# A change to a kernel

A Trainium2 kernel in raw Bass. Each change is traced through the code before it is run; then its result is given, and at the end why.

## The inputs

From the reference program:

~~~python
kernel_name = 'mk_adj_resnorm_d2_adj_r2_2b12ed'
_drawn_inputs = setup_inputs
def setup_inputs(seed: int=0):
    np.random.seed(seed)
    _w = jnp.asarray
    def _rec_inputs():
        import jax
        import jax.numpy as jnp
        _gk = jax.random.key(seed)
        x = -0.000929 + 1 * jax.random.normal(jax.random.fold_in(_gk, 1), (2048, 128), jnp.float32)
        _w = (1.0 + jnp.arange(2048, dtype=jnp.float32)) ** (-0.5)
        _w = _w / _w.mean()
        _pij = jnp.clip(0.000976562 * _w[:, None] * _w[None, :], 0.0, 1.0)
        _a = jax.random.uniform(jax.random.fold_in(_gk, 2), (2048, 2048)) < _pij
        _a = jnp.logical_or(_a, jnp.eye(2048, dtype=bool))
        _af = _a.astype(jnp.float32)
        _af = _af * jax.random.uniform(jax.random.fold_in(_gk, 3), (2048, 2048), jnp.float32, 0.05, 1)
        adj = _af
        return (x, adj)
    x, adj = _rec_inputs()
    def _L0_gnn_setup():
        import jax, jax.numpy as jnp
        import numpy as np
        N = 4096
        D = 128
        key = jax.random.key(seed)
        kx, ka, kw1, kw2 = jax.random.split(key, 4)
        x = jax.random.normal(kx, (N, D), dtype=jnp.float32)
        A = jax.random.uniform(ka, (N, N), dtype=jnp.float32)
        s = 0.05
        W1 = jax.random.normal(kw1, (D, D), dtype=jnp.float32) * s
        b1 = jnp.zeros((D,), dtype=jnp.float32)
        W2 = jax.random.normal(kw2, (D, D), dtype=jnp.float32) * s
        b2 = jnp.zeros((D,), dtype=jnp.float32)
        return {'x': x, 'A': A, 'W1': W1, 'b1': b1, 'W2': W2, 'b2': b2}
    _L0_gnn_all = _L0_gnn_setup()
    _L0_gnn_in = {k: v for k, v in _L0_gnn_all.items() if k in ('W1', 'b1', 'W2', 'b2')}
    del _L0_gnn_all
    def _L1_gnn_setup():
        import jax, jax.numpy as jnp
        import numpy as np
        N = 4096
        F_IN = 128
        FILTERS = 128
        EDGE_PROB = 0.004
        key = jax.random.key(seed)
        k_x, k_a, k_w1, k_w2, k_w3 = jax.random.split(key, 5)
        x = jax.random.normal(k_x, (N, F_IN), dtype=jnp.float32)
        A = (jax.random.uniform(k_a, (N, N)) < EDGE_PROB).astype(jnp.float32)
        scale = 1.0 / np.sqrt(F_IN)
        W1 = jax.random.normal(k_w1, (F_IN, FILTERS), dtype=jnp.float32) * scale
        W2 = jax.random.normal(k_w2, (F_IN, FILTERS), dtype=jnp.float32) * scale
        W3 = jax.random.normal(k_w3, (F_IN, FILTERS), dtype=jnp.float32) * scale
        return {'x': x, 'A': A, 'W1': W1, 'W2': W2, 'W3': W3}
    _L1_gnn_all = _L1_gnn_setup()
    _L1_gnn_in = {k: v for k, v in _L1_gnn_all.items() if k in ('W1', 'W2', 'W3')}
    del _L1_gnn_all
    return {'x': x, 'adj': adj, 'L0_gnn_W1': _L0_gnn_in['W1'], 'L0_gnn_b1': _L0_gnn_in['b1'], 'L0_gnn_W2': _L0_gnn_in['W2'], 'L0_gnn_b2': _L0_gnn_in['b2'], 'L1_gnn_W1': _L1_gnn_in['W1'], 'L1_gnn_W2': _L1_gnn_in['W2'], 'L1_gnn_W3': _L1_gnn_in['W3']}
def setup_inputs(seed=0):
    import zlib
    import numpy as np
    out = dict(_drawn_inputs(seed))
    spreads = {'L0_gnn_b1': (0.0, 0.1), 'L0_gnn_b2': (0.0, 0.1)}
    factors = {}
    for name, (base, spread) in spreads.items():
        noise = np.random.default_rng([zlib.crc32(name.encode()), seed]).standard_normal(out[name].shape)
        drawn = base * np.exp(spread * noise) if base else spread * noise
        out[name] = jnp.asarray(drawn.astype(out[name].dtype))
    for name, factor in factors.items():
        out[name] = (out[name] * factor).astype(out[name].dtype)
    return out
~~~

## The kernel

This version passes the check below. Lines that stand in the diff are not repeated here, as marked.

~~~python
from contextlib import ExitStack
import concourse.bass as bass
from concourse import mybir
P = 128
N = 2048
D = 128
TILES = N // P
CHUNK = 512
CHUNKS = N // CHUNK
TPC = CHUNK // P
GROUPS = 4
STREAMED = TILES // GROUPS - 1
BLOCKS = GROUPS * STREAMED
RING = 4
HOPS = 5
NORMED = (1, 4)
# ... lines 17 to 24 stand in the diff
ACT = mybir.ActivationFunctionType
# ... lines 26 to 44 stand in the diff
        if at in after:
            steps.append(after[at])
    return steps
STEPS = all_steps()
def streamed(k):
    return k % (STREAMED + 1) != STREAMED
# ... lines 51 to 71 stand in the diff
            for n in shape[1:]:
                size *= n
            place[0] += (size + 31) // 32 * 32
            return nc.alloc_sbuf_tensor_at(name, shape, dt, offset=at)
        def psum(name, shape, dt=F32):
            return ctx.enter_context(nc.psum_tensor(name, shape, dt))
# ... lines 78 to 85 stand in the diff
        ring_high = sb("ring_high", [P, RING, CHUNK], F32R)
        ring_low = sb("ring_low", [P, RING, CHUNK], F32R)
        operand_high = sb("operand_high", [P, 2, TILES, D], F32R)
        operand_low = sb("operand_low", [P, 2, TILES, D], F32R)
# ... lines 90 to 98 stand in the diff
        variance = sb("variance", [P, TPC])
        neg_mean = sb("neg_mean", [P, TPC])
        exponent = sb("exponent", [P, TPC])
        rstd = sb("rstd", [P, TPC])
        shift = sb("shift", [P, TPC])
        filters = psum("filters", [P, CHUNKS, CHUNK])
        pair = psum("pair", [P, 2, CHUNK])
        turned = psum("turned", [P, TPC, D])
# ... lines 107 to 121 stand in the diff
        low_used = sem("low_used")
        resident_high_ready = sem("resident_high_ready")
        resident_low_ready = sem("resident_low_ready")
        lift_high_ready = sem("lift_high_ready")
        lift_low_ready = sem("lift_low_ready")
        chunk_summed = sem("chunk_summed")
        chunk_evacuated = sem("chunk_evacuated")
        post_multiplied = sem("post_multiplied")
        operand_high_ready = sem("operand_high_ready")
        operand_low_ready = sem("operand_low_ready")
        residual_added = sem("residual_added")
        stats_ready = sem("stats_ready")
        moments_ready = sem("moments_ready")
        variance_ready = sem("variance_ready")
        exponent_ready = sem("exponent_ready")
# ... lines 137 to 142 stand in the diff
        last_hop_groups = [slice(c * TPC, (c + 1) * TPC) for c in range(CHUNKS - 1)]
        last_hop_groups += [slice(t, t + half_tiles) for t in range(TILES - TPC, TILES, half_tiles)]
        last_banks = [weighted, turned]
        whole_groups = len(NORMED) * CHUNKS - 1
        def sums_of(hop, c):
            if hop in (0, 1, 4):
                return filters[:, c, :]
            if hop == 2:
                return filters[:, 3, :] if c == 2 else pair[:, c % 3, :]
            return pair[:, (c + 1) % 2, :]
        def operands(hop, c):
# ... lines 154 to 195 stand in the diff
        def _(pool):
            nc.gpsimd.memset(ident[:], 0.0).then_inc(ident_zero, 1)
            pool.wait_ge(ident_zero, 1)
            nc.gpsimd.affine_select(out=ident[:], in_=ident[:], compare_op=ALU.not_equal, fill=1.0, base=0,
                                    pattern=[[-1, P]], channel_multiplier=1).then_inc(ident_ready, 1)
            nc.gpsimd.memset(exponent[:], -0.5).then_inc(exponent_ready, 1)
            pool.wait_ge(exponent_ready, 1)
            def root(n, part):
                pool.wait_ge(variance_ready, n + 1)
                nc.gpsimd.tensor_tensor(rstd[:, part], variance[:, part], exponent[:, part], ALU.pow
# ... lines 206 to 233 stand in the diff
                elif hop == 2:
                    pe.wait_ge(residual_added, CHUNKS)
            def post(hop, c):
                pe.wait_ge(chunk_evacuated, hop * CHUNKS + c + 1)
                if (hop, c) == (1, 0):
                    pe.wait_ge(ident_ready, 1)
                elif (hop, c) == (3, 0):
                    pe.wait_ge(layer_1_in, 16)
                elif (hop, c) == (0, 0):
                    pe.wait_ge(layer_0_in, 16)
                bank_free(hop, c)
                for t in range(TPC):
                    tile = chunk_t[:, t * P:(t + 1) * P]
                    if hop in (0, 3):
                        w = V3 if hop else W2
                        last = nc.tensor.matmul(weighted[:, t, :], tile, par[:, w:w + D], start=True, stop=True)
                    else:
                        last = nc.tensor.transpose(turned[:, t, :], tile, ident[:])
                last.then_inc(post_multiplied, 1)
# ... lines 253 to 263 stand in the diff
                    first, last = k == 0 and hop != 4, k == TILES - 1
                if i < STREAMED:
                    a_high, a_low = ring_high[:, n % RING, :], ring_low[:, n % RING, :]
                    pe.wait_ge(high_ready, n + 1)
                else:
                    a_high, a_low = resident_high[:, c, j, :], resident_low[:, c, j, :]
                    if hop == 0:
                        pe.wait_ge(resident_high_ready, c * GROUPS + j + 1)
                nc.tensor.matmul(bank, y_low, a_high, start=first, stop=False)
                used = nc.tensor.matmul(bank, y_high, a_high, start=False, stop=False)
                if i < STREAMED:
                    used.then_inc(high_used, 1)
                    pe.wait_ge(low_ready, n + 1)
                elif hop == 0:
                    pe.wait_ge(resident_low_ready, c * GROUPS + j + 1)
                used = nc.tensor.matmul(bank, y_high, a_low, start=False, stop=last)
                if i < STREAMED:
                    used.then_inc(low_used, 1)
                if k == TILES - 1:
                    used.then_inc(chunk_summed, 1)
            pe.wait_ge(warm_ready, 1)
            for _ in range(WARM):
                nc.tensor.matmul(turned[:, 0, :], chunk_t[:, 0:P], chunk_t[:, 0:P], start=True, stop=True)
            n = 0
            for at, (hop, c, k) in enumerate(STEPS):
                for h in range(HOPS):
                    for chunk in range(CHUNKS):
                        if (h, chunk) != (HOPS - 1, CHUNKS - 1) and post_step(h, chunk) == at:
# ... lines 292 to 300 stand in the diff
                    pe.wait_ge(operand_low_ready, operands(hop - 1, k // TPC))
                tile_products(hop, c, k, n)
                n += streamed(k)
            pe.wait_ge(residual_added, residuals(HOPS - 1, CHUNKS - 2))
            for half in range(HALVES):
                pe.wait_ge(chunk_evacuated, HOPS * CHUNKS + half)
                for t in range(half_tiles):
                    k = half * half_tiles + t
                    last = nc.tensor.transpose(last_banks[half][:, t, :], chunk_t[:, k * P:(k + 1) * P], ident[:])
                last.then_inc(post_multiplied, 1)
# ... lines 311 to 333 stand in the diff
                    source = turned[:] if hop == 2 else weighted[:]
# ... lines 335 to 361 stand in the diff
            n = 0
            for hop, c, k in STEPS:
# ... lines 364 to 374 stand in the diff
                        act.wait_ge(high_used, n - RING + 1)
                        act.wait_ge(low_ready, n - RING + 1)
                    if k == WIDE:
                        act.wait_ge(chunk_summed, hop * CHUNKS + c + 1)
                        source = sums_of(hop, c)
                    else:
                        if hop == 0:
                            act.wait_ge(adj_in[c][j * STREAMED + i], 16)
                        source = adj[:, c, j * STREAMED + i, :]
                    nc.scalar.activation(ring_high[:, n % RING, :], source, ACT.Copy).then_inc(high_ready, 1)
                    n += 1
                elif hop == 0:
                    act.wait_ge(resident_in[c][j], 16)
                    nc.scalar.activation(resident_high[:, c, j, :], resident_raw[:, c, j, :], ACT.Copy
                                         ).then_inc(resident_high_ready, 1)
            for n in range(ITEMS, ITEMS + OVERHANG):
                visits(n)
            act.wait_ge(chunk_summed, HOPS * CHUNKS)
            act.wait_ge(post_multiplied, HOPS * CHUNKS - 1)
            for half in range(HALVES):
                part = slice(half * half_tiles * P, (half + 1) * half_tiles * P)
                nc.scalar.activation(chunk_t[:, part], filters[:, CHUNKS - 1, part], ACT.Copy, scale=1.0 / 3.0
                                     ).then_inc(chunk_evacuated, 1)
        @block.vector
        def _(dve):
# ... lines 400 to 416 stand in the diff
                dve.wait_ge(moments_ready, n + 1)
                if n:
                    dve.wait_ge(shift_ready, min(n, whole_groups))
                part = slice(at, at + count)
                nc.vector.tensor_scalar(neg_mean[:, part], moments[:, part, 0], -1.0, None, ALU.mult)
                nc.vector.tensor_scalar(variance[:, part], moments[:, part, 1], EPS, None, ALU.add
                                        ).then_inc(variance_ready, 1)
            def operand_tiles(hop, c):
                part = slice(c * TPC, (c + 1) * TPC)
                dve.wait_ge(operand_high_ready, operands(hop, c))
                high, low = operand_high[:, (hop + 1) % 2, part, :], operand_low[:, (hop + 1) % 2, part, :]
# ... lines 428 to 438 stand in the diff
                        residual(hop, c)
# ... lines 440 to 452 stand in the diff
            n = 0
            for hop, c, k in STEPS:
# ... lines 455 to 466 stand in the diff
                        dve.wait_ge(low_used, n - RING + 1)
                    dve.wait_ge(high_ready, n + 1)
                    source = sums_of(hop, c) if k == WIDE else adj[:, c, j * STREAMED + i, :]
                    nc.vector.tensor_tensor(ring_low[:, n % RING, :], source, ring_high[:, n % RING, :].bitcast(F32),
                                            ALU.subtract).then_inc(low_ready, 1)
                    n += 1
                elif hop == 0:
                    dve.wait_ge(resident_high_ready, c * GROUPS + j + 1)
                    nc.vector.tensor_tensor(resident_low[:, c, j, :], resident_raw[:, c, j, :],
                                            resident_high[:, c, j, :].bitcast(F32), ALU.subtract
                                            ).then_inc(resident_low_ready, 1)
            for n in range(ITEMS, ITEMS + OVERHANG):
                visits(n)
            groups = [range(t.start, t.stop) for t in last_hop_groups[-HALVES:]]
            for half, tiles in enumerate(groups):
                part = nodes[:, tiles.start:tiles.stop, :]
                dve.wait_ge(post_multiplied, HOPS * CHUNKS + half)
# ... lines 484 to 499 stand in the diff
    from concourse.bass_utils import run_bass_kernel_spmd
# ... lines 501 to 511 stand in the diff
    ins = [nc.dram_tensor(name, a.shape, F32, kind="ExternalInput").ap() for name, a in arrays.items()]
    out_rows = nc.dram_tensor("out_rows", (P, TILES, D), F32, kind="ExternalOutput").ap()
    graph_layers(nc, *ins, out_rows)
    r = run_bass_kernel_spmd(nc, [arrays], core_ids=[0])
    return np.asarray(r.results[0]["out_rows"]).transpose(1, 0, 2).reshape(N, D)
~~~

## The check

Each version is built for the chip and then run in the instruction-level simulator with its race detector on. The run must end, and the outputs must be finite and agree with the reference within bounds. A version can fail by a data race, a semaphore race, a deadlock, NaN or inf, wrong values, a read of memory that it has not written, or a refusal by the build. The simulator fills memory that was never written with NaN and refuses most reads of bytes that still belong to an earlier tile.

## Change 1, to the kernel above

~~~diff
--- before.py
+++ after.py
@@ -17,8 +17,10 @@
 HALVES = 2
 EPS = 1e-5
 WIDE = TILES
+LIFTS = {0: 0, 2: 1, 3: 2}
 X_GROUPS = ((0, 1), (1, 4), (4, 8), (8, 12), (12, 16))
-WARM = 9
+WARM = 7
+IN_FLIGHT = 16
 F32 = mybir.dt.float32
 F32R = mybir.dt.float32r
 ALU = mybir.AluOpType
@@ -26,19 +28,20 @@
 W2, B1, B2 = 0, D, D + 1
 V3 = B2 + 1
 PARAMS = V3 + D
+AHEAD = {1: 6, 2: 12}
+WIDE_AFTER = {(0, 1): 9, (2, 0): 9, (2, 1): 11}
 def tile_order(hop):
-    if hop != 2:
-        return [(hop, c, k) for c in range(CHUNKS) for k in range(TILES)]
-    early = TILES - TPC
-    order = [(hop, c, k) for c in (0, 1) for k in range(early)]
-    order += [(hop, c, k) for c in (0, 1) for k in range(early, TILES)]
-    return order + [(hop, c, k) for c in (2, 3) for k in range(TILES)]
-def wide_after(hop, c):
-    return {(2, 0): 9, (2, 1): 11}.get((hop, c), 7)
+    last = [(hop, c, k) for c in (2, 3) for k in range(TILES)]
+    if hop == 0:
+        return [(hop, c, g + t) for g in range(0, TILES, TPC) for c in (0, 1) for t in range(TPC)] + last
+    early, ahead = TILES - TPC, AHEAD.get(hop, 0)
+    order = [(hop, 0, k) for k in range(early)] + [(hop, 1, k) for k in range(ahead)]
+    order += [(hop, 0, k) for k in range(early, TILES)] + [(hop, 1, k) for k in range(ahead, TILES)]
+    return order + last
 def all_steps():
     order = [step for hop in range(HOPS) for step in tile_order(hop)]
-    after = {order.index((hop, c, TILES - 1)) + wide_after(hop, c): (hop, c, WIDE)
-             for hop in (2, 3) for c in range(CHUNKS)}
+    after = {order.index((hop, c, TILES - 1)) + WIDE_AFTER.get((hop, c), 7): (hop, c, WIDE)
+             for hop in LIFTS for c in range(CHUNKS)}
     steps = []
     for at, step in enumerate(order):
         steps.append(step)
@@ -51,21 +54,27 @@
 def end_of(hop, c):
     return STEPS.index((hop, c, TILES - 1)) + 1
 def post_step(hop, c):
+    if hop == 0:
+        return STEPS.index((hop, c, WIDE)) + 6
     return end_of(hop, c) + (8 if (hop, c) == (2, 1) else 4)
 BEFORE = [0]
 for _, _, _k in STEPS:
     BEFORE.append(BEFORE[-1] + streamed(_k))
 ITEMS = BEFORE[-1]
-OVERHANG = 8
-def chunk_ends(n):
-    return [(hop, c) for hop in range(HOPS) for c in range(CHUNKS)
-            if (hop, c) != (HOPS - 1, CHUNKS - 1) and BEFORE[end_of(hop, c)] + RING == n]
+APPLIED = 6
+OVERHANG = 12
+LIFT_PARTS = {(0, 2, 0): 1, (1, 2, 0): 2}
+def item_of(hop, c):
+    return BEFORE[STEPS.index((hop, c, WIDE))]
+def evacuations(n):
+    return [(hop, c) for hop in range(HOPS) for c in range(CHUNKS) if (hop, c) != (HOPS - 1, CHUNKS - 1)
+            and (item_of(hop, c) + 1 if hop == 0 else BEFORE[end_of(hop, c)]) + RING == n]
 def posts(n, later):
     return [(hop, c) for hop in range(HOPS) for c in range(CHUNKS)
             if (hop, c) != (HOPS - 1, CHUNKS - 1) and BEFORE[post_step(hop, c)] + RING + later == n]
-def graph_layers(nc: bass.Bass, a_t, lead_in, x_rows, params, lifts, out_rows):
+def graph_layers(nc: bass.Bass, a_t, x_rows, params, lifts, out_rows):
     with ExitStack() as ctx:
-        place = [2048]
+        place = [1152]
         def sb(name, shape, dt=F32):
             at = place[0]
             size = 4
@@ -78,8 +87,6 @@
         def sem(name):
             return ctx.enter_context(nc.semaphore(name))
         adj = sb("adj", [P, CHUNKS, BLOCKS, CHUNK])
-        lead_blocks = range(BLOCKS - 5, BLOCKS)
-        lead = nc.alloc_sbuf_tensor_at("lead", [P, 1 + TILES, D], F32, offset=place[0] - 5 * CHUNK * 4)
         resident_high = sb("resident_high", [P, CHUNKS, GROUPS, CHUNK], F32R)
         resident_raw = nc.alloc_sbuf_tensor_at("resident_raw", [P, CHUNKS, GROUPS, CHUNK], F32, offset=place[0])
         resident_low = sb("resident_low", [P, CHUNKS, GROUPS, CHUNK], F32R)
@@ -90,9 +97,9 @@
         nodes = sb("nodes", [P, TILES, D])
         chunk_t = sb("chunk_t", [P, CHUNK])
         par = sb("par", [P, PARAMS])
-        lift_high = sb("lift_high", [P, 2, D], F32R)
-        lift_raw = nc.alloc_sbuf_tensor_at("lift_raw", [P, 2, D], F32, offset=place[0])
-        lift_low = sb("lift_low", [P, 2, D], F32R)
+        lift_high = sb("lift_high", [P, len(LIFTS), D], F32R)
+        lift_raw = nc.alloc_sbuf_tensor_at("lift_raw", [P, len(LIFTS), D], F32, offset=place[0])
+        lift_low = sb("lift_low", [P, len(LIFTS), D], F32R)
         ident = sb("ident", [P, P])
         stats = sb("stats", [P, TPC, 6])
         moments = sb("moments", [P, TPC, 2])
@@ -107,15 +114,13 @@
         weighted = psum("weighted", [P, TPC, D])
         adj_in = [[sem(f"adj_in{c}_{n}") for n in range(BLOCKS)] for c in range(CHUNKS)]
         resident_in = [[sem(f"resident_in{c}_{j}") for j in range(GROUPS)] for c in range(CHUNKS)]
-        lead_sems = [sem(f"lead_in{g}") for g in range(len(X_GROUPS))]
+        x_in = [sem(f"x_in{g}") for g in range(len(X_GROUPS))]
         layer_0_in = sem("layer_0_in")
-        x_in = sem("x_in")
         lifts_in = sem("lifts_in")
         layer_1_in = sem("layer_1_in")
         warm_ready = sem("warm_ready")
         ident_zero = sem("ident_zero")
         ident_ready = sem("ident_ready")
-        first_multiplied = sem("first_multiplied")
         high_ready = sem("high_ready")
         low_ready = sem("low_ready")
         high_used = sem("high_used")
@@ -137,6 +142,7 @@
         rstd_ready = sem("rstd_ready")
         shift_ready = sem("shift_ready")
         normalised = sem("normalised")
+        last_normalised = sem("last_normalised")
         out_stored = sem("out_stored")
         block = ctx.enter_context(nc.Block())
         half_tiles = TPC // HALVES
@@ -154,42 +160,44 @@
             return len(X_GROUPS) + hop * CHUNKS + c + 1
         def residuals(hop, c):
             return NORMED.index(hop) * CHUNKS + c + 1
-        def x_bank(g):
-            return turned if g % 2 else weighted
+        def sets(hop):
+            return 1 if hop == 0 else 2
+        def lift_set(n):
+            return slice(0, 1) if n == 1 else slice(1, len(LIFTS))
         @block.sync
         def _(sp):
+            def arrival(c, k):
+                j, i = k // (STREAMED + 1), k % (STREAMED + 1)
+                return adj_in[c][j * STREAMED + i] if i < STREAMED else resident_in[c][j]
             def load(c, k):
                 j, i = k // (STREAMED + 1), k % (STREAMED + 1)
-                if i < STREAMED:
-                    n = j * STREAMED + i
-                    if c == CHUNKS - 1 and n == lead_blocks[0]:
-                        sp.wait_ge(first_multiplied, len(X_GROUPS))
-                    sp.dma_start(adj[:, c, n, :], a_t[c, :, k, :]).then_inc(adj_in[c][n], 16)
-                else:
-                    sp.dma_start(resident_raw[:, c, j, :], a_t[c, :, k, :]).then_inc(resident_in[c][j], 16)
-            def lead_part(g):
-                first, last = X_GROUPS[g]
-                part = slice(first + (g > 0), last + 1)
-                sp.dma_start(lead[:, part, :], lead_in[:, part, :]).then_inc(lead_sems[g], 16)
-            lead_part(0)
-            for k in range(1, TILES):
-                if k == 1:
-                    lead_part(1)
-                elif k % TPC == 2 and k // TPC + 2 < len(X_GROUPS):
-                    lead_part(k // TPC + 2)
-                elif k == TILES - TPC:
+                place = adj[:, c, j * STREAMED + i, :] if i < STREAMED else resident_raw[:, c, j, :]
+                sp.dma_start(place, a_t[c, :, k, :]).then_inc(arrival(c, k), 16)
+            def load_x(g):
+                part = slice(*X_GROUPS[g])
+                sp.dma_start(nodes[:, part, :], x_rows[:, part, :]).then_inc(x_in[g], 16)
+            load_x(0)
+            load_x(1)
+            tiles = [(c, k) for hop, c, k in tile_order(0)]
+            for n, (c, k) in enumerate(tiles):
+                if n == 0:
+                    continue
+                for g, (first, _) in enumerate(X_GROUPS):
+                    if g > 1 and (c, k) == (0, first):
+                        load_x(g)
+                if n >= IN_FLIGHT:
+                    sp.wait_ge(arrival(*tiles[n - IN_FLIGHT]), 16)
+                load(c, k)
+                if n == 24:
+                    sp.dma_start(lift_raw[:, lift_set(1), :], lifts[:, lift_set(1), :]).then_inc(lifts_in, 16)
                     sp.dma_start(par[:, W2:V3], params[:, W2:V3]).then_inc(layer_0_in, 16)
-                load(0, k)
-            for c in range(1, CHUNKS):
-                for k in range(TILES):
-                    if streamed(k):
-                        sp.wait_ge(adj_in[c - 1][k // (STREAMED + 1) * STREAMED + k % (STREAMED + 1)], 16)
-                    load(c, k)
-            sp.dma_start(nodes[:], x_rows[:]).then_inc(x_in, 16)
-            sp.dma_start(lift_raw[:], lifts[:]).then_inc(lifts_in, 16)
+            sp.dma_start(lift_raw[:, lift_set(2), :], lifts[:, lift_set(2), :]).then_inc(lifts_in, 16)
             sp.dma_start(par[:, V3:], params[:, V3:]).then_inc(layer_1_in, 16)
             for n, tiles in enumerate(last_hop_groups):
-                sp.wait_ge(normalised, CHUNKS + n + 1)
+                if n < CHUNKS - 1:
+                    sp.wait_ge(normalised, (CHUNKS + n + 1) * TPC)
+                else:
+                    sp.wait_ge(last_normalised, n - CHUNKS + 2)
                 sp.dma_start(out_rows[:, tiles, :], nodes[:, tiles, :]).then_inc(out_stored, 16)
             sp.wait_ge(out_stored, 16 * len(last_hop_groups))
         @block.gpsimd
@@ -206,28 +214,17 @@
                                         ).then_inc(rstd_ready, 1)
             for n in range(whole_groups):
                 if n:
-                    pool.wait_ge(normalised, n)
+                    pool.wait_ge(normalised, n * TPC)
                 root(n, slice(0, TPC))
                 pool.wait_ge(rstd_ready, n + 1)
                 nc.gpsimd.tensor_tensor(shift[:], neg_mean[:], rstd[:], ALU.mult).then_inc(shift_ready, 1)
-            pool.wait_ge(normalised, whole_groups)
+            pool.wait_ge(normalised, whole_groups * TPC)
             for half in range(HALVES):
                 root(whole_groups + half, slice(half * half_tiles, (half + 1) * half_tiles))
         @block.tensor
         def _(pe):
-            def first_products(g):
-                pe.wait_ge(lead_sems[g], 16)
-                if g >= 2:
-                    pe.wait_ge(operand_low_ready, g - 1)
-                first, last = X_GROUPS[g]
-                for t in range(first, last):
-                    done = nc.tensor.matmul(x_bank(g)[:, t - first, :], lead[:, 1 + t, :], lead[:, 0, :],
-                                            start=True, stop=True)
-                done.then_inc(first_multiplied, 1)
             def bank_free(hop, c):
-                if hop == 0 and c == 0:
-                    pe.wait_ge(operand_low_ready, len(X_GROUPS))
-                elif hop in (0, 2, 3) and c > 0:
+                if hop in (0, 2, 3) and c > 0:
                     pe.wait_ge(operand_low_ready, operands(hop, c - 1))
                 elif hop in NORMED and c > 0:
                     pe.wait_ge(residual_added, residuals(hop, c - 1))
@@ -253,11 +250,11 @@
             def tile_products(hop, c, k, n):
                 j, i = k // (STREAMED + 1), k % (STREAMED + 1)
                 if k == WIDE:
-                    bank = filters[:, c, :]
-                    y_high, y_low = lift_high[:, hop - 2, :], lift_low[:, hop - 2, :]
-                    first, last = hop == 2, False
-                    if (hop, c) == (2, 0):
-                        pe.wait_ge(lift_low_ready, 1)
+                    bank = filters[:, c, :] if hop else pair[:, c % 2, :]
+                    y_high, y_low = lift_high[:, LIFTS[hop], :], lift_low[:, LIFTS[hop], :]
+                    first, last = hop < 3, hop == 0
+                    if c == 0 and hop < 3:
+                        pe.wait_ge(lift_low_ready, sets(hop))
                 else:
                     bank = sums_of(hop, c)
                     y_high, y_low = operand_high[:, hop % 2, k, :], operand_low[:, hop % 2, k, :]
@@ -292,9 +289,6 @@
                             post(h, chunk)
                 if hop == 0 and c == 0:
                     for g, (first, _) in enumerate(X_GROUPS):
-                        if max(first - 2, 0) == k or (first == 1 and k == 0):
-                            first_products(g)
-                    for g, (first, _) in enumerate(X_GROUPS):
                         if first == k:
                             pe.wait_ge(operand_low_ready, g + 1)
                 elif c == 0 and k % TPC == 0 and k != WIDE:
@@ -311,23 +305,27 @@
         @block.scalar
         def _(act):
             def evacuate(hop, c):
-                act.wait_ge(chunk_summed, hop * CHUNKS + c + 1)
+                if hop == 0:
+                    act.wait_ge(low_used, item_of(hop, c) + 1)
+                else:
+                    act.wait_ge(chunk_summed, hop * CHUNKS + c + 1)
                 if hop or c:
                     act.wait_ge(post_multiplied, hop * CHUNKS + c)
-                sums = sums_of(hop, c)
                 if hop < 2:
                     if (hop, c) == (0, 0):
                         act.wait_ge(layer_0_in, 16)
                     b = B2 if hop else B1
-                    nc.scalar.activation(chunk_t[:], sums, ACT.Relu, bias=par[:, b:b + 1]).then_inc(chunk_evacuated, 1)
+                    source = sums_of(hop, c) if hop else pair[:, c % 2, :]
+                    nc.scalar.activation(chunk_t[:], source, ACT.Relu, bias=par[:, b:b + 1]).then_inc(chunk_evacuated, 1)
                 elif hop < 4:
-                    nc.scalar.activation(chunk_t[:], sums, ACT.Copy).then_inc(chunk_evacuated, 1)
+                    nc.scalar.activation(chunk_t[:], sums_of(hop, c), ACT.Copy).then_inc(chunk_evacuated, 1)
                 else:
-                    nc.scalar.activation(chunk_t[:], sums, ACT.Copy, scale=1.0 / 3.0).then_inc(chunk_evacuated, 1)
+                    nc.scalar.activation(chunk_t[:], sums_of(hop, c), ACT.Copy, scale=1.0 / 3.0
+                                         ).then_inc(chunk_evacuated, 1)
             def operand_tiles(hop, c):
                 part = slice(c * TPC, (c + 1) * TPC)
                 if hop == 1:
-                    act.wait_ge(normalised, c + 1)
+                    act.wait_ge(normalised, (c + 1) * TPC)
                     source = nodes[:, part, :]
                 else:
                     act.wait_ge(post_multiplied, hop * CHUNKS + c + 1)
@@ -335,27 +333,31 @@
                 nc.scalar.activation(operand_high[:, (hop + 1) % 2, part, :], source, ACT.Copy
                                      ).then_inc(operand_high_ready, 1)
             def x_tiles(g):
-                first, last = X_GROUPS[g]
-                act.wait_ge(first_multiplied, g + 1)
-                nc.scalar.activation(operand_high[:, 0, first:last, :], x_bank(g)[:, 0:last - first, :], ACT.Copy
+                part = slice(*X_GROUPS[g])
+                act.wait_ge(x_in[g], 16)
+                nc.scalar.activation(operand_high[:, 0, part, :], nodes[:, part, :], ACT.Copy
                                      ).then_inc(operand_high_ready, 1)
-            def norm_apply(hop, c):
-                act.wait_ge(shift_ready, residuals(hop, c))
-                for t in range(TPC):
-                    tile = nodes[:, c * TPC + t, :]
-                    last = nc.scalar.activation(tile, tile, ACT.Identity, bias=shift[:, t:t + 1],
-                                                scale=rstd[:, t:t + 1])
-                last.then_inc(normalised, 1)
+            def lift_part(n):
+                act.wait_ge(lifts_in, 16 * n)
+                nc.scalar.activation(lift_high[:, lift_set(n), :], lift_raw[:, lift_set(n), :], ACT.Copy
+                                     ).then_inc(lift_high_ready, 1)
+            def norm_apply(hop, c, t):
+                tile = nodes[:, c * TPC + t, :]
+                if t == 0:
+                    act.wait_ge(shift_ready, residuals(hop, c))
+                nc.scalar.activation(tile, tile, ACT.Identity, bias=shift[:, t:t + 1], scale=rstd[:, t:t + 1]
+                                     ).then_inc(normalised, 1)
             def visits(n):
-                for hop, c in chunk_ends(n):
+                for hop, c in evacuations(n):
                     evacuate(hop, c)
                 for hop, c in posts(n, 0):
                     if hop in (0, 2, 3):
                         operand_tiles(hop, c)
-                for hop, c in posts(n, 5):
-                    if hop in NORMED:
-                        norm_apply(hop, c)
-                for hop, c in posts(n, 6):
+                for t in range(TPC):
+                    for hop, c in posts(n, APPLIED + t):
+                        if hop in NORMED:
+                            norm_apply(hop, c, t)
+                for hop, c in posts(n, APPLIED + TPC):
                     if hop == 1:
                         operand_tiles(hop, c)
             act.dma_start(adj[:, 0, 0, :], a_t[0, :, 0, :]).then_inc(adj_in[0][0], 16)
@@ -364,11 +366,10 @@
                 j, i = k // (STREAMED + 1), k % (STREAMED + 1)
                 if hop == 0 and c == 0:
                     for g, (first, _) in enumerate(X_GROUPS):
-                        if max(first - 1, 0) == k:
+                        if first == k:
                             x_tiles(g)
-                if (hop, c, k) == (1, 2, 0):
-                    act.wait_ge(lifts_in, 16)
-                    nc.scalar.activation(lift_high[:], lift_raw[:], ACT.Copy).then_inc(lift_high_ready, 1)
+                if (hop, c, k) in LIFT_PARTS:
+                    lift_part(LIFT_PARTS[hop, c, k])
                 if i < STREAMED:
                     visits(n)
                     if n >= RING:
@@ -400,17 +401,15 @@
             def residual(hop, c):
                 group = nodes[:, c * TPC:(c + 1) * TPC, :]
                 dve.wait_ge(post_multiplied, hop * CHUNKS + c + 1)
-                if (hop, c) == (1, 0):
-                    dve.wait_ge(x_in, 16)
-                elif (hop, c) == (4, 0):
-                    dve.wait_ge(normalised, CHUNKS)
+                if (hop, c) == (4, 0):
+                    dve.wait_ge(normalised, CHUNKS * TPC)
                 nc.vector.tensor_tensor(group, turned[:], group, ALU.add).then_inc(residual_added, 1)
-            def norm_stats(tiles):
+            def norm_stats(tiles, at=0):
                 for t, tile in enumerate(tiles):
-                    last = nc.vector.bn_stats(stats[:, t, :], nodes[:, tile, :])
+                    last = nc.vector.bn_stats(stats[:, at + t, :], nodes[:, tile, :])
                 last.then_inc(stats_ready, 1)
             def norm_moments(n, count, at=0):
-                dve.wait_ge(stats_ready, n + 1)
+                dve.wait_ge(stats_ready, n + min(n + 1, whole_groups) + 1 if n >= whole_groups else 2 * n + 2)
                 for t in range(count):
                     last = nc.vector.bn_aggr(moments[:, at + t, :], stats[:, t, :])
                 last.then_inc(moments_ready, 1)
@@ -428,11 +427,16 @@
                 source = {1: nodes[:, part, :], 2: turned[:]}.get(hop, weighted[:])
                 nc.vector.tensor_tensor(low, source, high.bitcast(F32), ALU.subtract).then_inc(operand_low_ready, 1)
             def x_tiles(g):
-                first, last = X_GROUPS[g]
+                part = slice(*X_GROUPS[g])
                 dve.wait_ge(operand_high_ready, g + 1)
-                nc.vector.tensor_tensor(operand_low[:, 0, first:last, :], x_bank(g)[:, 0:last - first, :],
-                                        operand_high[:, 0, first:last, :].bitcast(F32), ALU.subtract
+                nc.vector.tensor_tensor(operand_low[:, 0, part, :], nodes[:, part, :],
+                                        operand_high[:, 0, part, :].bitcast(F32), ALU.subtract
                                         ).then_inc(operand_low_ready, 1)
+            def lift_part(n):
+                dve.wait_ge(lift_high_ready, n)
+                nc.vector.tensor_tensor(lift_low[:, lift_set(n), :], lift_raw[:, lift_set(n), :],
+                                        lift_high[:, lift_set(n), :].bitcast(F32), ALU.subtract
+                                        ).then_inc(lift_low_ready, 1)
             def visits(n):
                 for hop, c in posts(n, 0):
                     if hop in NORMED:
@@ -440,13 +444,16 @@
                 for hop, c in posts(n, 1):
                     if hop in (0, 2, 3):
                         operand_tiles(hop, c)
-                    else:
-                        dve.wait_ge(residual_added, residuals(hop, c))
-                        norm_stats(range(c * TPC, (c + 1) * TPC))
-                for hop, c in posts(n, 2):
+                for half in range(HALVES):
+                    for hop, c in posts(n, 1 + half):
+                        if hop in NORMED:
+                            first = c * TPC + half * half_tiles
+                            dve.wait_ge(residual_added, residuals(hop, c))
+                            norm_stats(range(first, first + half_tiles), half * half_tiles)
+                for hop, c in posts(n, 3):
                     if hop in NORMED:
                         norm_moments(residuals(hop, c) - 1, TPC)
-                for hop, c in posts(n, 7):
+                for hop, c in posts(n, APPLIED + TPC + 1):
                     if hop == 1:
                         operand_tiles(hop, c)
             nc.vector.memset(chunk_t[:, 0:P], 0.0).then_inc(warm_ready, 1)
@@ -455,12 +462,10 @@
                 j, i = k // (STREAMED + 1), k % (STREAMED + 1)
                 if hop == 0 and c == 0:
                     for g, (first, _) in enumerate(X_GROUPS):
-                        if max(first - 1, 0) == k:
+                        if first == k:
                             x_tiles(g)
-                if (hop, c, k) == (1, 2, 0):
-                    dve.wait_ge(lift_high_ready, 1)
-                    nc.vector.tensor_tensor(lift_low[:], lift_raw[:], lift_high[:].bitcast(F32), ALU.subtract
-                                            ).then_inc(lift_low_ready, 1)
+                if (hop, c, k) in LIFT_PARTS:
+                    lift_part(LIFT_PARTS[hop, c, k])
                 if i < STREAMED:
                     visits(n)
                     if n >= RING:
@@ -484,16 +489,15 @@
                 nc.vector.tensor_tensor(part, last_banks[half][:, 0:half_tiles, :], part, ALU.add
                                         ).then_inc(residual_added, 1)
                 dve.wait_ge(residual_added, residuals(HOPS - 1, CHUNKS - 1) + half)
-                norm_stats(tiles)
+                norm_stats(tiles, half * half_tiles)
                 norm_moments(whole_groups + half, half_tiles, half * half_tiles)
-            dve.wait_ge(normalised, whole_groups)
             for half, tiles in enumerate(groups):
                 dve.wait_ge(rstd_ready, whole_groups + half + 1)
                 for t, tile in enumerate(tiles):
                     t += half * half_tiles
                     last = nc.vector.tensor_scalar(nodes[:, tile, :], nodes[:, tile, :], moments[:, t, 0:1],
                                                    rstd[:, t:t + 1], ALU.subtract, ALU.mult)
-                last.then_inc(normalised, 1)
+                last.then_inc(last_normalised, 1)
 def kernel(x, adj, L0_gnn_W1, L0_gnn_b1, L0_gnn_W2, L0_gnn_b2, L1_gnn_W1, L1_gnn_W2, L1_gnn_W3):
     import numpy as np
     import concourse.bacc as bacc
@@ -501,11 +505,10 @@
     x, adj = np.asarray(x), np.asarray(adj)
     arrays = {
         "a_t": adj.reshape(CHUNKS, CHUNK, TILES, P).transpose(0, 3, 2, 1),
-        "lead_in": np.concatenate([np.asarray(L0_gnn_W1)[:, None, :], x.T.reshape(D, TILES, P)], axis=1),
         "x_rows": x.reshape(TILES, P, D).transpose(1, 0, 2),
         "params": np.concatenate([np.asarray(L0_gnn_W2), np.asarray(L0_gnn_b1)[:, None],
                                   np.asarray(L0_gnn_b2)[:, None], np.asarray(L1_gnn_W3)], axis=1),
-        "lifts": np.stack([np.asarray(L1_gnn_W1), np.asarray(L1_gnn_W2)], axis=1),
+        "lifts": np.stack([np.asarray(L0_gnn_W1), np.asarray(L1_gnn_W1), np.asarray(L1_gnn_W2)], axis=1),
     }
     arrays = {name: np.ascontiguousarray(a) for name, a in arrays.items()}
     nc = bacc.Bacc("TRN2", target_bir_lowering=False, num_devices=1, dynamic_dma_scratch_size=1024)
~~~

### Trace

1. Hunks, in order.
- Constants: `LIFTS` gives hop 0 a WIDE step. `WARM` is 7, and `IN_FLIGHT` is new.
- `tile_order`, `AHEAD`, `WIDE_AFTER`: step order. Hop 0 interleaves chunks 0 and 1.
- `post_step`, `evacuations`, `item_of`, `APPLIED`, `OVERHANG`, `LIFT_PARTS`: visit timing.
- `place` starts at 1152; `lead` goes; the lift buffers take three slots.
- Semaphores: `x_in` becomes a list, `first_multiplied` goes, `last_normalised` is new.
- Sync: windowed loads, x loaded into `nodes`, lifts in two DMAs on `lifts_in`, new output waits.
- Pool: `normalised` is counted per tile.
- PE: `first_products` goes; the hop 0 WIDE step targets `pair[:, c % 2]`.
- ACT: evacuation, x tiles, lift parts, norm per tile.
- DVE: statistics in halves with offset `at`, new `stats_ready` thresholds, lift parts, the tail.
- Host: `lead_in` goes, and `lifts` stacks three matrices.

2. Space in bytes per partition.
- `adj` 98304, the two resident buffers 65536, the rings 16384, the operands 32768: 212992.
- `nodes` 8192, `chunk_t` 2048, `par` 1032 padded to 1056: 224288.
- Lifts 2 × 1536, `ident` 512, `stats` 96, `moments` 32, five small tiles 160: 228160.
- With the start at 1152 the end is 229312. The Trainium skill's SBUF page gives 224 KiB, 229376, and the builder's scratch is set to 1024. By that figure it fits by 64 bytes.

3. Step order.
- Hop 0 ends (0,0,15) at index 27 and (0,1,15) at 31. WIDE 0 follows index 34, which is (0,2,2), and WIDE 1 follows index 40, which is (0,2,8).
- `streamed(16)` is true, so WIDE is a ring item.
- `LIFT_PARTS` puts part 1 at (0,2,0), ahead of WIDE 0. PE waits `lift_low_ready` for `sets(0)` = 1. Part 2 at (1,2,0) precedes hop 2, which waits for 2.

4. Can hop 0 evacuation deadlock?
- ACT visits at item + 5 and waits `low_used` for item + 1. PE needs only items up to `item` for that, and they are already emitted.
- Post(0,0) falls at step 41, six steps after WIDE at 35. The steps between are k = 3 to 7, with residents 3 and 7, so PE needs items through item + 3. It does not depend on the item that ACT is holding back.
- For (0,3), WIDE follows (1,0,7). Then come k = 8 to 11 and (1,1,0), and post precedes (1,1,1).
- With B items before that post, PE runs (1,1,1..5), items B to B+3, and then waits at (1,0,12) for the operand that DVE makes at visit B+5. DVE first emits B+4, whose ring slot needs item B consumed, and it is. No cycle forms.

5. Are the pair and filter banks reused safely?
- WIDE 2 writes `pair[:, 0]` after PE has passed post(0,0), which waits `chunk_evacuated` for 1.
- Hop 1 starts `filters[:, 0]` after PE has waited `low_ready` for WIDE 0, so DVE's read is complete. WIDE 3 reads `filters[:, 3]` while PE works in bank 0.
- `first` and `last` are both true for the hop 0 lift, so that group starts and stops cleanly.

6. Hop 1 timing with `AHEAD`.
- Post(1,0) is before (1,1,10) and post(1,1) before (1,2,4), seven items later.
- Chunk 0 is normalised at visits B0+10 to B0+13. Chunk 1's residual is at B0+11, its statistics at B0+12 and B0+13, its moments at B0+14.
- Pool waits `normalised` for 4 before overwriting `rstd`, and DVE waits `shift_ready` before overwriting `neg_mean`.
- After post(1,3), PE has 6 + 9 = 15 items before (2,0,12). DVE makes the operand at visit B+15, before item B+15. The margin is sufficient.
- The last whole group finishes at ITEMS+4, inside `OVERHANG` 12.

7. x and removed waits.
- `nodes` is filled per group under `x_in[g]`. ACT waits it; DVE waits `operand_high_ready`; PE waits `operand_low_ready`.
- The dropped `x_in` wait in `residual` is covered through DVE's own five `operand_high_ready` waits.
- The tail's removed `normalised` wait is covered through Pool, which waits for 28 before the last roots; DVE waits `rstd_ready`.

8. `lifts_in`: can `act.wait_ge(lifts_in, 16 * n)` with n = 1 be met by the second DMA?
- Sync issues part 1 at n = 24 and part 2 after the last load. Between them it waits only adjacency arrivals, never `lifts_in`.
- The Trainium skill's DMA page says two DMAs in flight sharing a semaphore can mix their counts and that completion is not FIFO per engine. By that rule alone, nothing strictly orders part 1's completion before part 2's increments.
- In practice Sync has awaited many later loads on that queue first. Whether the detector credits that is not visible. This is a possible semaphore race.

9. `stats_ready` counts.
- A whole group n gives two increments and waits 2n+2: for n = 0, 2; for n = 6, 14.
- The tail has n = 7: 7 + 7 + 1 = 15, and n = 8: 8 + 7 + 1 = 16. The tail's halves give 15 and 16. The counts agree.

10. Do the indices agree too? The writer is now `nc.vector.bn_stats(stats[:, at + t, :], nodes[:, tile, :])`. The reader remains `nc.vector.bn_aggr(moments[:, at + t, :], stats[:, t, :])`.
- Whole groups: the halves write slots 0–1 and 2–3; the reader has `at` = 0 and count 4. They agree.
- Tail half 0: `norm_stats(tiles, 0)` writes slots 0–1 for tiles 12 and 13, and the moments read 0–1. They agree.
- Tail half 1: `norm_stats(tiles, 2)` writes slots 2–3 for tiles 14 and 15. `norm_moments(8, 2, 2)` runs t = 0, 1, so it fills `moments[:, 2:4]` from `stats[:, 0:2]`, which still hold tiles 12 and 13.
- The final `tensor_scalar` then normalises tiles 14 and 15 with the mean and root of rows 256 earlier. All values are finite and initialised. Rows differ in mean and variance through their random neighbours, so 256 of 2048 output rows are off well beyond rounding.

11. Remaining: output waits. n = 3 waits `last_normalised` for 3 − 4 + 2 = 1 and n = 4 waits for 2. DVE gives one per half. The first three wait `normalised` for 20, 24, 28, which ACT reaches.

12. Weighing. The slot mismatch of step 10 happens on every schedule and gives finite wrong rows. The shared `lifts_in` of step 8 is possible but depends on how queue order is credited. The forecast is wrong values in the last two tiles, with a semaphore race as the alternative.

Verdict before the run: it gives wrong values (chance of passing: 4 in 100).

### Result

The version deadlocked.

~~~text
DeadlockException: Deadlock detected!
simulate(): machine quiescent with 15 timeline(s) still parked — deadlock:
  Core 0: ACT waits for PE, PE waits for ACT.
  Core 0: ACT is stuck at I-1987 (EventSemaphore, just before kernel.py:385): high_used (Sem177) is 6 and must be >= 7. PE I-308 (Matmult, kernel.py:270) would add 1, but comes 5 instructions after I-301, where PE is stuck; 245 more instructions would add to it.
  Core 0: PE is stuck at I-301 (Matmult, kernel.py:269): resident_high_ready (Sem179) is 3 and must be >= 5. ACT I-1994 (Activation, kernel.py:389) would add 1, but comes 4 instructions after I-1987, where ACT is stuck; 12 more instructions would add to it.
  Core 0: DVE is stuck at I-2947 (TensorT
~~~

## Trying a fix

PE wants `resident_high_ready` 5 at (0,1,3), from `c * GROUPS + j + 1`. The new `tile_order(0)` alternates chunks, so that tile is ACT's second resident. ACT has counted (0,0,3), (0,1,3), (0,0,7), hence 3, and cannot emit item 10 before `high_used` reaches 7; PE stopped after six items. The DVE line is cut. Each resident wait must use the emission position: 2j + c + 1 for chunks 0 and 1, the old number after. Renumbering keeps the interleave; PE's low wait and DVE's high wait share the slip. A traced fault is mended too: step 10's `stats` read needs `at + t`; and for step 8's doubt a Sync wait on `lifts_in` has part 1's count complete before part 2 is issued.

~~~diff
--- before.py
+++ after.py
@@ -163,4 +163,6 @@
         def sets(hop):
             return 1 if hop == 0 else 2
+        def resident_count(c, j):
+            return (2 * j + c if c < 2 else c * GROUPS + j) + 1
         def lift_set(n):
             return slice(0, 1) if n == 1 else slice(1, len(LIFTS))
@@ -192,4 +194,5 @@
                     sp.dma_start(lift_raw[:, lift_set(1), :], lifts[:, lift_set(1), :]).then_inc(lifts_in, 16)
                     sp.dma_start(par[:, W2:V3], params[:, W2:V3]).then_inc(layer_0_in, 16)
+            sp.wait_ge(lifts_in, 16)
             sp.dma_start(lift_raw[:, lift_set(2), :], lifts[:, lift_set(2), :]).then_inc(lifts_in, 16)
             sp.dma_start(par[:, V3:], params[:, V3:]).then_inc(layer_1_in, 16)
@@ -266,5 +269,5 @@
                     a_high, a_low = resident_high[:, c, j, :], resident_low[:, c, j, :]
                     if hop == 0:
-                        pe.wait_ge(resident_high_ready, c * GROUPS + j + 1)
+                        pe.wait_ge(resident_high_ready, resident_count(c, j))
                 nc.tensor.matmul(bank, y_low, a_high, start=first, stop=False)
                 used = nc.tensor.matmul(bank, y_high, a_high, start=False, stop=False)
@@ -273,5 +276,5 @@
                     pe.wait_ge(low_ready, n + 1)
                 elif hop == 0:
-                    pe.wait_ge(resident_low_ready, c * GROUPS + j + 1)
+                    pe.wait_ge(resident_low_ready, resident_count(c, j))
                 used = nc.tensor.matmul(bank, y_high, a_low, start=False, stop=last)
                 if i < STREAMED:
@@ -412,5 +415,5 @@
                 dve.wait_ge(stats_ready, n + min(n + 1, whole_groups) + 1 if n >= whole_groups else 2 * n + 2)
                 for t in range(count):
-                    last = nc.vector.bn_aggr(moments[:, at + t, :], stats[:, t, :])
+                    last = nc.vector.bn_aggr(moments[:, at + t, :], stats[:, at + t, :])
                 last.then_inc(moments_ready, 1)
                 dve.wait_ge(moments_ready, n + 1)
@@ -477,5 +480,5 @@
                     n += 1
                 elif hop == 0:
-                    dve.wait_ge(resident_high_ready, c * GROUPS + j + 1)
+                    dve.wait_ge(resident_high_ready, resident_count(c, j))
                     nc.vector.tensor_tensor(resident_low[:, c, j, :], resident_raw[:, c, j, :],
                                             resident_high[:, c, j, :].bitcast(F32), ALU.subtract
~~~

The waits become 1 to 8 across chunks 0 and 1 in emission order, and 9 to 16 after, so PE and DVE wait for exactly their tile. The Sync wait depends only on a DMA already issued, so it closes no cycle. No space is added, and `at` is 0 for whole groups. The remaining risk is a later fault in the new visit timing or in buffer reuse that the early deadlock hid. Chance of passing: 83 in 100.

The patched version passed the check.

The run confirms that the renumbered waits clear the deadlock; the patched version was not run on a chip. The patch cures the fault and keeps the interleave. No run tested the `stats[:, at + t, :]` hunk alone, so it is not proven. That wait gives up little, since Sync has awaited many later loads on that queue first.

## Why change 1 failed

The deciding rule comes from the code: a counting wait must be at least its tile's place in production order, unless another wait already covers that tile, and no more than the ring of four lets ACT reach before that tile is consumed. Before the change, the chunk-major order made `c * GROUPS + j + 1` equal to the production count. The same formula was also too low at (0,0,7), which asked for 2 though its tile is the third; there the wait for 5 at (0,1,3) already covers that tile. The cycle is in the program's own waits, so a chip would hang too.

The trace in hindsight. No step ran hop 0's first resident tiles. Step 4 asked only about evacuation, mentioned "residents 3 and 7" and ended "No cycle forms" without quoting the resident waits. Step 3 had the new order, yet counts tied to the old one were assumed to hold. Step 12 is false where it says that the slot mismatch happens on every schedule, because the deadlock in hop 0 keeps every schedule from reaching the tail; its forecast of wrong values fails for the same reason.

Step 4 also misplaces hop 0's last lift: it follows (1,0,6), index 63 + 7 = 70, and the post precedes (1,1,0). The items before (1,0,12) are then B to B+4, which still suffices.

Step 10's slot mismatch is real by the code, but the first run stopped before the tail, and the patched version reads the matching slots. Wrong values from it alone: not run.

Step 8's doubt does not hold: part 2's increments were ordered after part 1's, because Sync had awaited later 128-partition loads on that queue first, and by the DMA page each engine's increment lands only after every earlier write from that engine. The patched version makes Sync wait for part 1 as well.

To carry over. When a change reorders the loop that produces counted increments, recompute every unchanged wait on those semaphores from the new order, starting at the first tile whose position moved.
